# A change to a kernel

A Trainium2 kernel in raw Bass. Each change is traced through the code before it is run; then its result is given, and at the end why.

## The inputs

From the reference program:

~~~python
kernel_name = 'mk_adaln_ffn_d2_seqx_r8_5d6784'
~~~

The reference program's inputs, by name, type and shape:

~~~text
x: float32 [128, 32, 512]
cond_128: float32 [128, 128]
fside_S_0: float32 [32]
L0_cond_W0: float32 [128, 128]
L0_cond_b0: float32 [128]
L0_cond_W1: float32 [128, 128]
L0_cond_b1: float32 [128]
L0_cond_W2: float32 [128, 8]
L0_cond_b2: float32 [8]
L0_cond_weight: float32 [8, 32, 32, 1]
L0_cond_bias_k: float32 [8, 32]
L0_ffn_W_up: float32 [512, 512]
L0_ffn_gate_w: float32 [4, 512]
L0_ffn_expert_bias: float32 [4]
L0_ffn_lora_A: float32 [4, 8, 512]
L0_ffn_lora_B: float32 [4, 512, 8]
L1_cond_weight: float32 [32, 8, 9]
L1_cond_c_weight: float32 [32, 128]
L1_ffn_W_base: float32 [512, 512]
L1_ffn_b_base: float32 [512]
L1_ffn_W_gate: float32 [8, 512]
L1_ffn_A: float32 [8, 16, 512]
L1_ffn_B: float32 [8, 512, 16]
~~~

## The kernel

This version passes the check below. Parts that the changes do not touch are left out, as marked.

~~~python
from contextlib import ExitStack
import concourse.bass as bass
from concourse import mybir
ALU = mybir.AluOpType
ACT = mybir.ActivationFunctionType
AX_X = mybir.AxisListType.X
F32 = mybir.dt.float32
F32R = mybir.dt.float32r
U32 = mybir.dt.uint32
P = 128
B = 128
C = 32
H = 512
SPT = P // C
NT = B // SPT
NQ = 4
NM = H // NQ
KC = H // P
E0, R0 = 4, 8
Z0 = E0 * R0
E1, R1 = 8, 16
KATT = 8
TAPS = 9
GROUPS = 4
GC = C // GROUPS
SLOTS = TAPS + NQ - 1
PAD = NM + 2
HALF = H // 2
L0W = H + Z0 + E0
L1W = HALF + E1 + P // 2
XQ = 16 * SPT
EARLY = 4 * P
REST = 3
LOWEST = -3.4028234663852886e38
def adaln_ffn(nc, x, cond, fside, W0, b0, W1, b1, W2, b2, wmix, bias_k, w_up, gate_w,
# ... lines 36 to 38 left out
    rows_dram = nc.dram_tensor("agg_rows", [B * C], F32, kind="Internal").ap()
    with ExitStack() as ctx:
        def sb(name, shape, dt=F32):
            return ctx.enter_context(nc.sbuf_tensor(name, shape, dt))
        def sem(name):
            return ctx.enter_context(nc.semaphore(name))
        def bank(name, banks=1):
            return ctx.enter_context(nc.psum_tensor(name, [P, banks, 512], F32))
        ps_mix, ps_conv, ps_turn, ps_ct = (bank(n) for n in ("ps_mix", "ps_conv", "ps_turn", "ps_ct"))
        ps_up, ps_base = bank("ps_up", 2), bank("ps_base", 2)
# ... lines 49 to 52 left out
        wmix_s, wconv_s = sb("wmix_s", [C, KATT, C]), sb("wconv_s", [C, GC * TAPS])
        ebias_s, bbase_s = sb("ebias_s", [P, E0]), sb("bbase_s", [P, H])
        wup_raw, wbase_raw = sb("wup_raw", [P, NQ, H]), sb("wbase_raw", [P, KC, H])
        ga_raw, a1_raw, g1_raw = sb("ga_raw", [Z0 + E0, H]), sb("a1_raw", [P, H]), sb("g1_raw", [E1, H])
        lb_raw, b1m_raw = sb("lb_raw", [P, E0, NQ, R0]), sb("b1m_raw", [P, E1, NQ, R1])
        ident = sb("ident", [P, P])
# ... lines 59 to 62 left out
        group_of = sb("group_of", [C, GROUPS])
# ... lines 64 to 76 left out
        base_hi = sb("base_hi", [P, NQ, 2, L1W], F32R)
        base_lo = sb("base_lo", [P, NQ, 2, L1W], F32R)
        lb_w, lb_tmp = sb("lb_w", [3 * Z0, H], F32R), sb("lb_tmp", [3 * Z0, H], F32R)
        b1_hi, b1_lo = sb("b1_hi", [P, H], F32R), sb("b1_lo", [P, H], F32R)
        taps = sb("taps", [C, GROUPS, GC, TAPS + 2 * (NQ - 1)])
        taps_q = sb("taps_q", [C, SLOTS, C, NQ])
        conv_hi, conv_lo = sb("conv_hi", [P, SLOTS, C], F32R), sb("conv_lo", [P, SLOTS, C], F32R)
# ... lines 84 to 96 left out
        xq = sb("xq", [P, SPT, PAD])
        xq_hi, xq_lo = sb("xq_hi", [P, SPT, PAD], F32R), sb("xq_lo", [P, SPT, PAD], F32R)
# ... lines 99 to 106 left out
        in_mix, in_bias, in_ctx, in_conv = sem("in_mix"), sem("in_bias"), sem("in_ctx"), sem("in_conv")
        in_rows, in_b1 = sem("in_rows"), sem("in_b1")
        in_up, in_small0, in_base, in_small1 = [sem("in_up0"), sem("in_up1")], sem("in_small0"), sem("in_base"), sem("in_small1")
        x_in = [sem("x_in0"), sem("x_in1")]
        rows_out, rows_in = sem("rows_out"), [sem("rows_in0"), sem("rows_in_rest")]
        xq_in, stored = sem("xq_in"), [sem("stored0"), sem("stored1")]
        ident_zero, ident_ready, consts_ready = sem("ident_zero"), sem("ident_ready"), sem("consts_ready")
        wctx_turned, wctx_copied, table_loaded = sem("wctx_turned"), sem("wctx_copied"), sem("table_loaded")
        masks_ready, taps_zero, taps_ready = sem("masks_ready"), sem("taps_zero"), sem("taps_ready")
# ... lines 116 to 121 left out
        aggb_ready, ctx_ready, attb_ready = sem("aggb_ready"), sem("ctx_ready"), sem("attb_ready")
        wmix_turned, wmix_ready, conv_turned, conv_ready = (sem("wmix_turned"), sem("wmix_ready"),
                                                            sem("conv_turned"), sem("conv_ready"))
        convhi_ready, in_fside = sem("convhi_ready"), sem("in_fside")
        wmix_copied, lane_copied, lb_copied, b1_copied = (sem("wmix_copied"), sem("lane_copied"),
                                                          sem("lb_copied"), sem("b1_copied"))
        fill_done, fill_hi, fill_lo = sem("fill_done"), sem("fill_hi"), sem("fill_lo")
        prod_done, gsum_done, mixw_done = sem("prod_done"), sem("gsum_done"), sem("mixw_done")
        mix_done, y32_done, yhi_done, ylo_done = sem("mix_done"), sem("y32_done"), sem("yhi_done"), sem("ylo_done")
# ... lines 131 to 133 left out
        xqhi_done, xqlo_done, ct_done = sem("xqhi_done"), sem("xqlo_done"), sem("ct_done")
        conv_done, c32_done, chi_done, clo_done = sem("conv_done"), sem("c32_done"), sem("chi_done"), sem("clo_done")
# ... lines 136 to 138 left out
        delta_done, out_done = sem("delta_done"), sem("out_done")
        fills = []
        for q in range(NQ):
            cols = slice(q * NM, (q + 1) * NM)
            fills.append(((in_up[q * 2 // NQ], 16), [wup_raw[:, q, k * P:(k + 1) * P] for k in range(KC)], KC, NM,
                          up_hi[:, :, cols], up_lo[:, :, cols]))
        ga = [ga_raw[:, k * P:(k + 1) * P] for k in range(KC)]
        fills.append(((in_small0, 48), ga, KC, Z0 + E0, up_hi[:, :, H:L0W], up_lo[:, :, H:L0W]))
        LB_FILL = len(fills)
        fills.append(((lb_copied, 1), [lb_rep[:, q].rearrange("m a e r -> m (a e r)")
                                        for q in range(NQ)], NQ, NM, None, None))
        for q in range(NQ):
            fills.append(((in_base, 32), [wbase_raw[:, dc, q:H:NQ] for dc in range(KC)], KC, P,
                          base_hi[:, q, :, 0:HALF].rearrange("m j (k d) -> m j k d", k=2),
                          base_lo[:, q, :, 0:HALF].rearrange("m j (k d) -> m j k d", k=2)))
        fills.append(((in_small1, 32), [g1_raw[:, q:H:NQ] for q in range(NQ)], NQ, E1,
                      base_hi[:, :, 0, HALF:HALF + E1], base_lo[:, :, 0, HALF:HALF + E1]))
        fills.append(((in_small1, 32), [a1_raw[:, q:H:NQ] for q in range(NQ)], NQ, P,
                      base_hi[:, :, :, HALF + E1:L1W], base_lo[:, :, :, HALF + E1:L1W]))
        fills.append(((b1_copied, 1), [b1m_t[:, q].rearrange("m e r -> m (e r)") for q in range(NQ)], NQ, NM,
                      b1_hi[:].rearrange("p (m q) -> p q m", q=NQ), b1_lo[:].rearrange("p (m q) -> p q m", q=NQ)))
        NF = len(fills)
        NF0 = LB_FILL + 1
        NF1, NF2 = NF0 + 1, NF0 + 5
        bank_of = [ps_up[:, 0], ps_up[:, 1], ps_base[:, 0], ps_base[:, 1], ps_ct[:, 0], ps_turn[:, 0],
                   ps_base[:, 0], ps_base[:, 1], ps_ct[:, 0], ps_conv[:, 0], ps_base[:, 0],
                   ps_base[:, 1], ps_conv[:, 0]]
        bank_free = [None, None, None, None, (wmix_ready, 1), None,
                     (fill_lo, 3), (fill_lo, 4), (fill_lo, 5), (ctx_ready, 1), (fill_lo, 7),
                     (fill_lo, 8), (fill_lo, 10)]
        assert len(bank_of) == len(bank_free) == NF
        def fill_bank(n, parts=P):
            _, _, cnt, width, hi, _ = fills[n]
            v = bank_of[n][0:parts, 0:cnt * width].rearrange("p (k d) -> p k d", k=cnt)
            if hi is not None and len(hi.shape) == 4:
                if hi.shape[2] == 2 and hi.shape[1] == 2:
                    v = v.rearrange("p (j k) d -> p j k d", j=2)
                else:
                    v = v.rearrange("p k (j d) -> p k j d", j=2)
            return v
        def once(tile):
            return not isinstance(tile, int) or 0 <= tile < NT
        def after(eng, sem, count):
            if not isinstance(count, int) or count > 0:
                eng.wait_ge(sem, count)
        FIRST, LAST = 4, NT - 2
        STEPS = NT + 2
        def iterate(eng, body):
            for i in range(FIRST):
                body(i, i % 2)
            with eng.Fori(FIRST // 2, LAST // 2) as pair:
                body(pair * 2, 0)
                body(pair * 2 + 1, 1)
            for i in range(LAST, STEPS):
                body(i, i % 2)
        def pair_count(i, par, off):
            return (i + (off - (par + off) % 2)) * 8 + 16
        def position_major(c):
            return c[:].rearrange("m p (b o) -> m b p o", b=SPT)
        block = ctx.enter_context(nc.Block())
        @block.sync
        def _(sp):
            def load_x(t, par):
                sp.dma_start(xt[:, par], x_rows[bass.ds(t * P, P), :]).then_inc(x_in[par], 16)
            def load_base(half):
                k2 = slice(half * KC // 2, (half + 1) * KC // 2)
                sp.dma_start(wbase_raw[:, k2], w_base.rearrange("(k p) h -> p k h", p=P)[:, k2])\
                    .then_inc(in_base, 16)
            sp.dma_start(cond_s[:], cond).then_inc(in_cond, 16)
            sp.dma_start(W0_s[:], W0).then_inc(in_mlp[0], 16)
            sp.dma_start(b0_s[:], b0.rearrange("(p a) -> p a", a=1)).then_inc(in_mlp[0], 16)
            sp.dma_start(W1_s[:], W1).then_inc(in_mlp[1], 16)
            sp.dma_start(b1_s[:], b1.rearrange("(p a) -> p a", a=1)).then_inc(in_mlp[1], 16)
            sp.dma_start(W2_s[:], W2).then_inc(in_mlp[2], 16)
            sp.dma_start(b2_s[:], b2.partition_broadcast(P)).then_inc(in_mlp[2], 16)
            sp.dma_start(biask_s[:], bias_k).then_inc(in_bias, 16)
            sp.dma_start(wmix_s[:], wmix.rearrange("k o i a -> o k (i a)")).then_inc(in_mix, 16)
            for half in range(2):
                q2 = slice(half * NQ // 2, (half + 1) * NQ // 2)
                sp.dma_start(wup_raw[:, q2], w_up.rearrange("(m q) h -> m q h", q=NQ)[:, q2])\
                    .then_inc(in_up[half], 16)
                if half == 0:
                    load_x(0, 0)
            sp.dma_start(wctx_s[:], wctx).then_inc(in_ctx, 16)
            load_base(0)
            sp.wait_ge(aggb_ready, 1)
            sp.dma_start(rows_dram.rearrange("(b o) -> b o", b=B), agg_b[:]).then_inc(rows_out, 16)
            load_base(1)
            sp.wait_ge(rows_out, 16)
            sp.dma_start(rows[:, 0:EARLY], rows_dram[0:EARLY].partition_broadcast(P)).then_inc(rows_in[0], 16)
            load_x(1, 1)
            sp.dma_start(ebias_s[:], ebias.partition_broadcast(P)).then_inc(in_rows, 16)
            sp.dma_start(g1_raw[:], w_gate).then_inc(in_small1, 16)
            sp.dma_start(a1_raw[:], a1.rearrange("e r d -> (e r) d")).then_inc(in_small1, 16)
            sp.dma_start(bbase_s[:], b_base.partition_broadcast(P)).then_inc(in_rows, 16)
            for q in range(NQ):
                sp.dma_start(fside_s[q * C:(q + 1) * C], fside.rearrange("(o a) -> o a", a=1))\
                    .then_inc(in_fside, 16)
            def body(i, par):
                if once(i):
                    sp.wait_ge(x1_done, i + 1)
                    after(sp, xqlo_done, i)
                    for b in range(SPT):
                        sp.dma_start(xq[:, b, 1:1 + NM], x1p[b * C:(b + 1) * C]).then_inc(xq_in, 16)
                    if not isinstance(i, int) or i + 2 < NT:
                        load_x(i + 2, par)
                if isinstance(i, int) and i < REST:
                    part = (B * C - EARLY) // REST
                    cols = slice(EARLY + i * part, B * C if i == REST - 1 else EARLY + (i + 1) * part)
                    sp.dma_start(rows[:, cols], rows_dram[cols].partition_broadcast(P)).then_inc(rows_in[1], 16)
                if once(i - 2):
                    sp.wait_ge(out_done, i - 1)
                    sp.dma_start(out_rows[bass.ds((i - 2) * P, P), :], ot[:, par]).then_inc(stored[par], 16)
            iterate(sp, body)
            for par in range(2):
                sp.wait_ge(stored[par], 16 * (NT // 2))
        @block.gpsimd
        def _(pool):
            pool.memset(ident[:], 0.0).then_inc(ident_zero, 1)
            pool.wait_ge(ident_zero, 1)
            pool.affine_select(out=ident[:], in_=ident[:], compare_op=ALU.not_equal, fill=1.0, base=0,
# ... lines 260 to 262 left out
            pool.dma_start(lb_raw[:].rearrange("m e q r -> m e (q r)"),
                           lora_b.rearrange("e (m q) r -> m e (q r)", q=NQ)).then_inc(in_small0, 16)
            pool.dma_start(wconv_s[:], wconv.rearrange("o i k -> o (i k)")).then_inc(in_conv, 16)
            pool.iota(iota8[:], [[1, E1]], base=0, channel_multiplier=0,
                      allow_small_or_imprecise_dtypes=True).then_inc(consts_ready, 1)
            pool.iota(iota_e[:], [[1, E0], [0, R0]], base=0, channel_multiplier=0,
                      allow_small_or_imprecise_dtypes=True).then_inc(consts_ready, 1)
            pool.memset(base_hi[:, :, 1, HALF:HALF + E1].bitcast(F32), 0.0).then_inc(consts_ready, 1)
            pool.memset(base_lo[:, :, 1, HALF:HALF + E1].bitcast(F32), 0.0).then_inc(consts_ready, 1)
            pool.memset(xq[:], 0.0).then_inc(consts_ready, 1)
            def make_prod(t):
                after(pool, gsum_done, t)
                pool.tensor_tensor(prod[:], wmix_t[:], att_b[:, bass.ds(t, 1), :].to_broadcast([P, C, KATT]),
                                   ALU.mult).then_inc(prod_done, 1)
            pool.wait_ge(in_small0, 48)
            for n in range(3):
                cp = pool.tensor_copy(lb_rep[:, :, n], lb_raw[:].rearrange("m e q r -> m q e r"))
            cp.then_inc(lb_copied, 1)
            pool.wait_ge(attb_ready, 1)
            pool.wait_ge(wmix_ready, 1)
            make_prod(0)
            make_prod(1)
            pool.wait_ge(in_conv, 16)
            pool.wait_ge(taps_zero, 1)
            pool.wait_ge(masks_ready, 6)
            pool.tensor_tensor(taps[:, :, :, NQ - 1:NQ - 1 + TAPS],
                               wconv_s[:].rearrange("o (i k) -> o i k", k=TAPS).unsqueeze(1)
                               .to_broadcast([C, GROUPS, GC, TAPS]),
                               group_of[:].unsqueeze(2).unsqueeze(3).to_broadcast([C, GROUPS, GC, TAPS]),
                               ALU.mult).then_inc(taps_ready, 1)
            pool.dma_start(b1m_raw[:].rearrange("m e q r -> m e (q r)"),
                           bb1.rearrange("e (m q) r -> m e (q r)", q=NQ)).then_inc(in_b1, 16)
            pool.wait_ge(y32_done, 1)
            pool.wait_ge(yhi_done, 1)
            pool.tensor_tensor(y_lo[:], y32[:], y_hi[:], ALU.subtract).then_inc(ylo_done, 1)
            pool.wait_ge(in_b1, 16)
            pool.tensor_copy(b1m_t[:], b1m_raw[:].rearrange("m e q r -> m q e r")).then_inc(b1_copied, 1)
            def body(i, par):
                if once(i + 2):
                    make_prod(i + 2)
                if once(i + 1):
                    pool.wait_ge(y32_done, i + 2)
                    pool.wait_ge(yhi_done, i + 2)
                    pool.tensor_tensor(y_lo[:], y32[:], y_hi[:], ALU.subtract).then_inc(ylo_done, 1)
                if isinstance(i, int) and i == 0:
                    pool.wait_ge(in_rows, 32)
                if once(i):
                    pool.wait_ge(x1_done, i + 1)
                    after(pool, out_done, i - 1)
                    pool.tensor_tensor(x1b[:, par].rearrange("p (m q) -> p m q", q=NQ),
                                       x1p[:].rearrange("p q m -> p m q"),
                                       bbase_s[:].rearrange("p (m q) -> p m q", q=NQ),
                                       ALU.add).then_inc(x1b_done, 1)
                    pool.wait_ge(xqhi_done, i + 1)
                    pool.wait_ge(xq_in, (i + 1) * XQ)
                    pool.tensor_tensor(xq_lo[:], xq[:], xq_hi[:], ALU.subtract).then_inc(xqlo_done, 1)
            iterate(pool, body)
        @block.scalar
        def _(act):
            act.wait_ge(ident_ready, 1)
            act.activation(h1T[:, 0:1], ident[:, 0:1], ACT.Gelu).then_inc(table_loaded, 1)
            act.wait_ge(in_mlp[0], 32)
            act.wait_ge(mlp_done, 1)
            act.wait_ge(table_loaded, 1)
            act.activation(h1T[:], ps_mix[:, 0, 0:P], ACT.Gelu, bias=b0_s[:, 0:1]).then_inc(gelu_done, 1)
            act.wait_ge(in_mlp[1], 32)
            act.wait_ge(mlp_done, 2)
            act.activation(h2T[:], ps_mix[:, 0, 0:P], ACT.Gelu, bias=b1_s[:, 0:1]).then_inc(gelu_done, 1)
            act.activation(ex[:, 0:1], ident[:, 0:1], ACT.Exp).then_inc(table_loaded, 1)
            def high_part(n):
                act.wait_ge(fill_done, n + 1)
                if n == LB_FILL:
                    v = fill_bank(n, 3 * Z0)
                    act.activation(lb_w[0:2 * Z0].rearrange("p (k d) -> p k d", k=NQ), v[0:2 * Z0],
                                   ACT.Copy).then_inc(fill_hi, 1)
                    act.activation(lb_tmp[2 * Z0:].rearrange("p (k d) -> p k d", k=NQ), v[2 * Z0:],
                                   ACT.Copy).then_inc(fill_hi, 1)
                else:
                    act.activation(fills[n][4], fill_bank(n), ACT.Copy).then_inc(fill_hi, 1)
            def y_high(t):
                act.wait_ge(y32_done, t + 1)
                act.activation(y_hi[:], y32[:], ACT.Copy).then_inc(yhi_done, 1)
            act.wait_ge(att_step, 3)
            act.wait_ge(table_loaded, 2)
            act.activation(ex[:], lg[:], ACT.Exp, bias=negm[:, 0:1], accum_out=exsum[:, 0:1]).then_inc(exp_done, 1)
            for n in range(LB_FILL):
                high_part(n)
            y_high(0)
            for n in range(LB_FILL, NF1):
                high_part(n)
            def body(i, par):
                if once(i - 2):
                    act.wait_ge(d2_ready, i - 1)
                    act.activation(e2[:], d2[:], ACT.Exp, accum_out=esum[:, 0:1]).then_inc(e2_ready, 1)
                    act.wait_ge(ht_done, i - 1)
                    act.activation(hT_hi[:], ps_turn[:, 0, 0:P], ACT.Copy).then_inc(hthi_done, 1)
                if isinstance(i, int) and i == 0:
                    for n in range(NF1, NF2):
                        high_part(n)
                if once(i):
                    act.wait_ge(zt_done, i + 1)
                    act.activation(zT[:], ps_turn[0:3 * Z0, 0, 0:P], ACT.Copy).then_inc(zT_ready, 1)
                if once(i - 1):
                    act.wait_ge(ct_done, i)
                    act.activation(position_major(c_hi), ps_ct[:, 0].rearrange("m (b p o) -> m b p o", b=SPT, p=NQ),
                                   ACT.Copy).then_inc(chi_done, 1)
                if once(i + 1):
                    y_high(i + 1)
                if isinstance(i, int) and i == 0:
                    act.wait_ge(conv_turned, 1)
                    act.activation(conv_hi[:], ps_ct[:, 0, 0:SLOTS * C].rearrange("p (s o) -> p s o", s=SLOTS),
                                   ACT.Copy).then_inc(convhi_ready, 1)
                    for n in range(NF2, NF):
                        high_part(n)
                    act.wait_ge(consts_ready, 5)
                if once(i):
                    act.wait_ge(xq_in, (i + 1) * XQ)
                    after(act, conv_done, i)
                    act.activation(xq_hi[:], xq[:], ACT.Copy).then_inc(xqhi_done, 1)
            iterate(act, body)
        @block.vector
        def _(dve):
            dve.wait_ge(ident_ready, 1)
            dve.memset(ones[:], 1.0).then_inc(masks_ready, 1)
            dve.tensor_reduce(quad[:], ident[:].rearrange("p (j r) -> p j r", j=SPT), AX_X, ALU.add)\
                .then_inc(masks_ready, 1)
            dve.tensor_reduce(lane4[:], ident[:].rearrange("p (t j) -> p j t", j=SPT), AX_X, ALU.add)\
                .then_inc(masks_ready, 1)
            dve.tensor_reduce(tile_of[:], ident[:].rearrange("p (t j) -> p t j", j=SPT), AX_X, ALU.add)\
                .then_inc(masks_ready, 1)
            dve.tensor_reduce(group_of[:], ident[0:C, 0:C].rearrange("p (g r) -> p g r", g=GROUPS), AX_X, ALU.add)\
                .then_inc(masks_ready, 1)
            dve.memset(gl0[:], LOWEST).then_inc(masks_ready, 1)
            dve.memset(taps[:], 0.0).then_inc(taps_zero, 1)
            def low_part(n):
                dve.wait_ge(fill_hi, n + 1 + (n >= LB_FILL))
                if n == LB_FILL:
                    dve.tensor_tensor(lb_w[2 * Z0:].rearrange("p (k d) -> p k d", k=NQ),
                                      fill_bank(n, 3 * Z0)[2 * Z0:],
                                      lb_tmp[2 * Z0:].rearrange("p (k d) -> p k d", k=NQ),
                                      ALU.subtract).then_inc(fill_lo, 1)
                else:
                    dve.tensor_tensor(fills[n][5], fill_bank(n), fills[n][4], ALU.subtract).then_inc(fill_lo, 1)
            def mix_sums(t):
                dve.wait_ge(prod_done, t + 1)
                dve.tensor_reduce(gsum[:], prod[:], AX_X, ALU.add).then_inc(gsum_done, 1)
            def mix_blocks(t):
                dve.wait_ge(gsum_done, t + 1)
                after(dve, mix_done, t)
                dve.tensor_tensor(mix_w[:], gsum[:].unsqueeze(1).to_broadcast([P, SPT, C]),
                                  quad[:].unsqueeze(2).to_broadcast([P, SPT, C]), ALU.mult)\
                    .then_inc(mixw_done, 1)
            def y_sum(t):
                if isinstance(t, int) and t == EARLY // P:
                    dve.wait_ge(rows_in[1], 16 * REST)
                dve.wait_ge(mix_done, t + 1)
                after(dve, ylo_done, t)
                dve.tensor_tensor(y32[:], ps_mix[:, 0].rearrange("p (k r) -> p k r", k=KC),
                                  rows[:, bass.ds(t * P, P)].unsqueeze(1).to_broadcast([P, KC, P]),
                                  ALU.add).then_inc(y32_done, 1)
            dve.wait_ge(cond_turned, 1)
            dve.tensor_copy(condT[:], ps_mix[:, 0, 0:P]).then_inc(cond_copied, 1)
            dve.wait_ge(in_mix, 16)
            dve.tensor_copy(wmix_rep[:], wmix_s[:].unsqueeze(2).to_broadcast([C, KATT, SPT, C]))\
                .then_inc(wmix_copied, 1)
            dve.wait_ge(masks_ready, 6)
            dve.tensor_copy(lane_rep[:], lane4[:].unsqueeze(2).to_broadcast([P, SPT, C])).then_inc(lane_copied, 1)
            dve.wait_ge(in_mlp[2], 32)
            dve.wait_ge(mlp_done, 3)
            dve.tensor_tensor(lg[:], ps_mix[:, 0, 0:KATT], b2_s[:], ALU.add).then_inc(att_step, 1)
            dve.wait_ge(att_step, 1)
            dve.reduce_max(mx[:], lg[:], AX_X).then_inc(att_step, 1)
            dve.wait_ge(att_step, 2)
            dve.tensor_scalar(negm[:], mx[:], -1.0, None, ALU.mult).then_inc(att_step, 1)
            dve.wait_ge(exp_done, 1)
            dve.reciprocal(exrec[:], exsum[:]).then_inc(att_step, 1)
            dve.wait_ge(att_step, 4)
            dve.tensor_scalar(att[:], ex[:], exrec[:, 0:1], None, ALU.mult).then_inc(att_step, 1)
            dve.wait_ge(att_step, 5)
            dve.wait_ge(masks_ready, 6)
            dve.tensor_tensor(att_spread[:], tile_of[:].unsqueeze(2).to_broadcast([P, NT, KATT]),
                              att[:].unsqueeze(1).to_broadcast([P, NT, KATT]), ALU.mult)\
                .then_inc(spread_ready, 1)
            dve.wait_ge(att_turned, 1)
            dve.tensor_copy(attT[:], ps_mix[0:KATT, 0, 0:P]).then_inc(attT_copied, 1)
            dve.wait_ge(aggb_done, 1)
            dve.tensor_copy(agg_b[:], ps_mix[:, 0, 0:C]).then_inc(aggb_ready, 1)
            dve.wait_ge(wmix_turned, 1)
            dve.tensor_copy(wmix_t[:], ps_ct[:, 0, 0:KATT * C].rearrange("p (k o) -> p o k", k=KATT))\
                .then_inc(wmix_ready, 1)
            dve.wait_ge(attb_done, 1)
            dve.tensor_copy(att_b[:], ps_conv[:, 0, 0:NT * KATT].rearrange("p (t k) -> p t k", k=KATT))\
                .then_inc(attb_ready, 1)
            mix_sums(0)
            mix_blocks(0)
            low_part(0)
            low_part(1)
            dve.wait_ge(wctx_turned, 1)
            dve.tensor_copy(wctxT[:], ps_conv[:, 0, 0:C].unsqueeze(1).to_broadcast([P, NQ, C])).then_inc(wctx_copied, 1)
            low_part(2)
            dve.wait_ge(rows_in[0], 16)
            y_sum(0)
            for n in range(3, NF1):
                low_part(n)
            dve.wait_ge(ctx_done, 1)
            dve.wait_ge(in_fside, 64)
            dve.tensor_scalar(biasT[:], ps_conv[:, 0, 0:B], fside_s[:, 0:1], None, ALU.add).then_inc(ctx_ready, 1)
            dve.wait_ge(taps_ready, 1)
            for q in range(NQ):
                dve.tensor_copy(taps_q[:, :, :, q],
                                taps[:, :, :, q:q + SLOTS].rearrange("o g i s -> o s (g i)"))\
                    .then_inc(taps_ready, 1)
            dve.wait_ge(in_rows, 32)
            def late_parts():
                dve.wait_ge(convhi_ready, 1)
                dve.tensor_tensor(conv_lo[:], ps_ct[:, 0, 0:SLOTS * C].rearrange("p (s o) -> p s o", s=SLOTS),
                                  conv_hi[:], ALU.subtract).then_inc(conv_ready, 1)
                for n in range(NF2, NF):
                    low_part(n)
            def turned_low(t):
                dve.wait_ge(hthi_done, t + 1)
                dve.tensor_tensor(hT_lo[:], ps_turn[:, 0, 0:P], hT_hi[:], ALU.subtract).then_inc(htlo_done, 1)
            G1 = 6
            G0 = 4
            def body(i, par):
                if once(i - 2):
                    t = i - 2
                    logits = ps_base[:, 0, HALF:HALF + E1]
                    dve.wait_ge(base_done, t + 1)
                    if once(i + 1):
                        mix_sums(i + 1)
                    dve.max(m81[:], logits).then_inc(gate1_step, 1)
                    dve.wait_ge(gate1_step, t * G1 + 1)
                    dve.tensor_scalar(d2[:], m81[:, 0:2], m81[:, 0:1], None, ALU.subtract).then_inc(d2_ready, 1)
                    dve.max_index(ix1[:], m81[:], logits).then_inc(gate1_step, 1)
                    dve.wait_ge(gate1_step, t * G1 + 2)
# ... lines 499 to 509 left out
                    for j in range(2):
                        e = slice(j * E1 // 2, (j + 1) * E1 // 2)
                        dve.scalar_tensor_tensor(
                            hw[:, e], ps_base[:, j, HALF + E1:L1W].rearrange("p (e r) -> p e r", r=R1),
                            erec[:, 0:1], route[:, e].unsqueeze(2).to_broadcast([P, E1 // 2, R1]),
                            ALU.mult, ALU.mult).then_inc(hw_done, 1)
                elif once(i + 1):
                    mix_sums(i + 1)
                if once(i):
# ... lines 519 to 532 left out
                    dve.scalar_tensor_tensor(zm[:], iota_e[:], ixf0[:, 0:1],
                                             ps_up[:, 1, HALF:HALF + Z0].rearrange("p (e r) -> p e r", r=R0),
                                             ALU.is_equal, ALU.mult).then_inc(z_ready, 1)
                    dve.wait_ge(z_ready, i * 3 + 1)
                    after(dve, zt_done, i)
                    dve.tensor_copy(zc[:, 0:3:2], zm[:].rearrange("p e r -> p (e r)").unsqueeze(1)
                                    .to_broadcast([P, 2, Z0])).then_inc(z_ready, 1)
                    dve.wait_ge(z_ready, i * 3 + 2)
                    dve.tensor_tensor(zc[:, 1], zm[:].rearrange("p e r -> p (e r)"), zc[:, 0], ALU.subtract)\
                        .then_inc(z_ready, 1)
                else:
                    if once(i + 1):
                        mix_blocks(i + 1)
                    if once(i - 2):
                        turned_low(i - 2)
                if isinstance(i, int) and i == 0:
                    for n in range(NF1, NF2):
                        low_part(n)
                if once(i - 1):
                    dve.wait_ge(conv_done, i)
                    after(dve, ct_done, i - 1)
                    dve.tensor_tensor(c32[:], ps_conv[:, 0].rearrange("p (b m) -> p b m", b=SPT),
                                      biasT[:, bass.ds((i - 1) * SPT, SPT)].unsqueeze(2)
                                      .to_broadcast([P, SPT, NM]), ALU.add).then_inc(c32_done, 1)
                if once(i - 2):
                    dve.wait_ge(delta_done, i - 1)
                    dve.wait_ge(x1b_done, i - 1)
# ... lines 560 to 570 left out
                        .then_inc(x1_done, 1)
                if once(i - 1):
                    dve.wait_ge(chi_done, i)
                    dve.tensor_tensor(position_major(c_lo),
                                      ps_ct[:, 0].rearrange("m (b p o) -> m b p o", b=SPT, p=NQ),
                                      position_major(c_hi), ALU.subtract).then_inc(clo_done, 1)
                if once(i + 1):
                    y_sum(i + 1)
                if isinstance(i, int) and i == 0:
                    late_parts()
            iterate(dve, body)
        @block.tensor
        def _(pe):
            pe.wait_ge(ident_ready, 1)
            def fill(n):
                load, blocks, cnt, width, _, _ = fills[n]
                pe.wait_ge(*load)
                if bank_free[n]:
                    pe.wait_ge(*bank_free[n])
                for k, src in enumerate(blocks):
                    rows_in_, cols = src.shape[0], width
                    outp = 3 * Z0 if n == LB_FILL else P
                    mm = pe.transpose(bank_of[n][0:outp, k * cols:(k + 1) * cols], src,
                                      ident[0:rows_in_, 0:rows_in_])
                mm.then_inc(fill_done, 1)
            pe.wait_ge(in_cond, 16)
            pe.transpose(ps_mix[:, 0, 0:P], cond_s[:], ident[:]).then_inc(cond_turned, 1)
            pe.wait_ge(in_mlp[0], 32)
            pe.wait_ge(cond_copied, 1)
            pe.matmul(ps_mix[:, 0, 0:P], W0_s[:], condT[:], start=True, stop=True).then_inc(mlp_done, 1)
            pe.wait_ge(in_mlp[1], 32)
            pe.wait_ge(gelu_done, 1)
            pe.matmul(ps_mix[:, 0, 0:P], W1_s[:], h1T[:], start=True, stop=True).then_inc(mlp_done, 1)
            pe.wait_ge(in_mlp[2], 32)
            pe.wait_ge(gelu_done, 2)
            pe.matmul(ps_mix[:, 0, 0:KATT], h2T[:], W2_s[:], start=True, stop=True).then_inc(mlp_done, 1)
            pe.wait_ge(wmix_copied, 1)
            for k in range(KATT):
                mm = pe.transpose(ps_ct[:, 0, k * C:(k + 1) * C],
                                  wmix_rep[:, k].rearrange("o b i -> o (b i)"), ident[0:C, 0:C])
            mm.then_inc(wmix_turned, 1)
            pe.wait_ge(att_step, 5)
            pe.transpose(ps_mix[0:KATT, 0, 0:P], att[:], ident[:]).then_inc(att_turned, 1)
            pe.wait_ge(in_bias, 16)
            pe.wait_ge(attT_copied, 1)
            pe.matmul(ps_mix[:, 0, 0:C], attT[:], biask_s[:], start=True, stop=True).then_inc(aggb_done, 1)
            pe.wait_ge(spread_ready, 1)
            pe.wait_ge(lane_copied, 1)
# ... lines 619 to 621 left out
            def turn_hw(t):
                pe.wait_ge(hw_done, (t + 1) * 2)
                pe.wait_ge(zT_ready, t + 2 if once(t + 1) else NT)
                pe.transpose(ps_turn[:, 0, 0:P], hw[:].rearrange("p e r -> p (e r)"), ident[:])\
                    .then_inc(ht_done, 1)
            def mix(t, par):
                pe.wait_ge(x_in[par], pair_of_x(t, par))
                pe.wait_ge(mixw_done, t + 1)
                after(pe, y32_done, t)
                for k in range(KC):
                    mm = pe.matmul(ps_mix[:, 0, k * P:(k + 1) * P], xt[:, par, k * P:(k + 1) * P],
                                   mix_w[:].rearrange("p b o -> p (b o)"), start=True, stop=True)
                mm.then_inc(mix_done, 1)
            def pair_of_x(t, par):
                return (t - par) * 8 + 16
            fill(0)
            fill(1)
            pe.wait_ge(in_ctx, 16)
            pe.wait_ge(attb_ready, 1)
            pe.transpose(ps_conv[:, 0, 0:C], wctx_s[:], ident[0:C, 0:C]).then_inc(wctx_turned, 1)
            fill(2)
            pe.wait_ge(aggb_ready, 1)
            mix(0, 0)
            pe.wait_ge(wctx_copied, 1)
            pe.matmul(ps_conv[:, 0, 0:B], wctxT[:].rearrange("c p o -> c (p o)"), condT[:], start=True, stop=True)\
                .then_inc(ctx_done, 1)
            for n in range(3, NF1):
                fill(n)
            pe.wait_ge(fill_lo, LB_FILL)
            def turn_taps():
                pe.wait_ge(taps_ready, 1 + NQ)
                pe.wait_ge(fill_lo, 9)
                for s in range(SLOTS):
                    mm = pe.transpose(ps_ct[:, 0, s * C:(s + 1) * C],
                                      taps_q[:, SLOTS - 1 - s].rearrange("o c q -> o (c q)"), ident[0:C, 0:C])
                mm.then_inc(conv_turned, 1)
            def body(i, par):
                if once(i):
                    pe.wait_ge(yhi_done, i + 1)
                    after(pe, x1_done, i)
                    for part, (lhs, weights) in enumerate(((y_hi, (up_hi, up_lo)), (y_lo, (up_hi,)))):
                        if part == 1:
                            pe.wait_ge(ylo_done, i + 1)
                        for k in range(KC):
                            for w in weights:
# ... lines 667 to 669 left out
                                mm = pe.matmul(ps_up[:, 1, 0:L0W - HALF], lhs[:, k], w[:, k, HALF:L0W],
                                               start=first, stop=(part == 1 and k == KC - 1),
                                               skip_group_check=True)
                    mm.then_inc(up_done, 1)
                if isinstance(i, int) and i == 0:
                    for n in range(NF1, NF2):
                        fill(n)
                    pe.wait_ge(fill_lo, NF0)
                if isinstance(i, int) and i == 1:
                    pe.wait_ge(consts_ready, 5)
                    pe.wait_ge(conv_ready, 1)
                    pe.wait_ge(fill_lo, NF)
                last = isinstance(i, int) and i >= NT
                if once(i - 2) and not last:
                    turn_hw(i - 2)
                if once(i - 1):
                    pe.wait_ge(xqhi_done, i)
                    after(pe, c32_done, i - 1)
                    for part, (rhs, weights) in enumerate(((xq_hi, (conv_hi, conv_lo)), (xq_lo, (conv_hi,)))):
                        if part == 1:
                            if last:
                                turn_hw(i - 2)
                            pe.wait_ge(xqlo_done, i)
                        for w in weights:
                            for d in (-1, 0, 1):
                                s = NQ - NQ * d
                                mm = pe.matmul(ps_conv[:, 0], w[:, s:s + NQ].rearrange("p s o -> p (s o)"),
                                               rhs[:, :, 1 + d:1 + d + NM], start=(w is conv_hi and part == 0
                                                                                   and d == -1),
                                               stop=(part == 1 and d == 1), skip_group_check=True)
                    mm.then_inc(conv_done, 1)
                elif last:
                    turn_hw(i - 2)
                if once(i):
# ... lines 704 to 706 left out
                    pe.transpose(ps_turn[0:3 * Z0, 0, 0:P], zc[:].rearrange("p a z -> p (a z)").bitcast(F32),
                                 ident[:]).then_inc(zt_done, 1)
                if once(i - 2):
                    pe.wait_ge(hthi_done, i - 1)
                    for n, (lhs, w) in enumerate(((hT_hi, b1_hi), (hT_hi, b1_lo), (hT_lo, b1_hi))):
                        if n == 2:
                            pe.wait_ge(htlo_done, i - 1)
                        for j in range(2):
                            mm = pe.matmul(ps_base[:, j, 0:HALF], lhs[:], w[:, j * HALF:(j + 1) * HALF],
                                           start=False, stop=(n == 2), skip_group_check=True)
                    mm.then_inc(delta_done, 1)
                if once(i):
                    pe.wait_ge(zT_ready, i + 1)
                    for j in range(2):
                        mm = pe.matmul(ps_up[:, j, 0:HALF], zT[:], lb_w[:, j * HALF:(j + 1) * HALF],
                                       start=False, stop=True, skip_group_check=True)
                    mm.then_inc(lb_done, 1)
                if once(i - 1):
                    pe.wait_ge(c32_done, i)
                    after(pe, clo_done, i - 1)
                    for b in range(SPT):
                        mm = pe.transpose(ps_ct[:, 0, b * P:(b + 1) * P], c32[:, b], ident[:])
                    mm.then_inc(ct_done, 1)
                if once(i + 1):
                    mix(i + 1, 1 - par)
                if isinstance(i, int) and i == 0:
                    turn_taps()
                    for n in range(NF2, NF):
                        fill(n)
                if once(i - 1):
                    pe.wait_ge(chi_done, i)
                    after(pe, out_done, i - 1)
                    for part, (lhs, weights) in enumerate(((c_hi, (base_hi, base_lo)), (c_lo, (base_hi,)))):
                        if part == 1:
                            pe.wait_ge(clo_done, i)
                        for q in range(NQ):
                            for w in weights:
                                first = part == 0 and q == 0 and w is base_hi
                                for j in range(2):
                                    mm = pe.matmul(ps_base[:, j, 0:L1W], lhs[:, q], w[:, q, j],
                                                   start=first, stop=(part == 1 and q == NQ - 1),
                                                   skip_group_check=True)
                    mm.then_inc(base_done, 1)
            iterate(pe, body)
_INS = ['x', 'cond_128', 'fside_S_0', 'L0_cond_W0', 'L0_cond_b0', 'L0_cond_W1', 'L0_cond_b1', 'L0_cond_W2',
# ... lines 752 to 754 left out
def kernel(**inputs):
# ... lines 756 to 761 left out
    for name in _INS:
        a = _np.ascontiguousarray(inputs[name])
        arrays[f"in_{name}"] = a
        args.append(nc.dram_tensor(f"in_{name}", a.shape, _mybir.dt.from_np(a.dtype), kind="ExternalInput").ap())
    out = nc.dram_tensor("out_x", (B, C, H), F32, kind="ExternalOutput")
# ... lines 767 to 769 left out
~~~

## The check

Each version is built for the chip and then run in the instruction-level simulator with its race detector on. The run must end, and the outputs must be finite and agree with the reference within bounds. A version can fail by a data race, a semaphore race, a deadlock, NaN or inf, wrong values, a read of memory that it has not written, or a refusal by the build. The simulator fills memory that was never written with NaN and refuses most reads of bytes that still belong to an earlier tile.

## Change 1, to the kernel above

~~~diff
--- before.py
+++ after.py
@@ -147,25 +147,25 @@
         LB_FILL = len(fills)
         fills.append(((lb_copied, 1), [lb_rep[:, q].rearrange("m a e r -> m (a e r)")
                                         for q in range(NQ)], NQ, NM, None, None))
+        fills.append(((in_small1, 32), [g1_raw[:, q:H:NQ] for q in range(NQ)], NQ, E1,
+                      base_hi[:, :, 0, HALF:HALF + E1], base_lo[:, :, 0, HALF:HALF + E1]))
         for q in range(NQ):
             fills.append(((in_base, 32), [wbase_raw[:, dc, q:H:NQ] for dc in range(KC)], KC, P,
                           base_hi[:, q, :, 0:HALF].rearrange("m j (k d) -> m j k d", k=2),
                           base_lo[:, q, :, 0:HALF].rearrange("m j (k d) -> m j k d", k=2)))
-        fills.append(((in_small1, 32), [g1_raw[:, q:H:NQ] for q in range(NQ)], NQ, E1,
-                      base_hi[:, :, 0, HALF:HALF + E1], base_lo[:, :, 0, HALF:HALF + E1]))
         fills.append(((in_small1, 32), [a1_raw[:, q:H:NQ] for q in range(NQ)], NQ, P,
                       base_hi[:, :, :, HALF + E1:L1W], base_lo[:, :, :, HALF + E1:L1W]))
         fills.append(((b1_copied, 1), [b1m_t[:, q].rearrange("m e r -> m (e r)") for q in range(NQ)], NQ, NM,
                       b1_hi[:].rearrange("p (m q) -> p q m", q=NQ), b1_lo[:].rearrange("p (m q) -> p q m", q=NQ)))
         NF = len(fills)
         NF0 = LB_FILL + 1
-        NF1, NF2 = NF0 + 1, NF0 + 5
+        NF1, NF2 = NF0 + 1, NF0 + 1 + NQ
         bank_of = [ps_up[:, 0], ps_up[:, 1], ps_base[:, 0], ps_base[:, 1], ps_ct[:, 0], ps_turn[:, 0],
-                   ps_base[:, 0], ps_base[:, 1], ps_ct[:, 0], ps_conv[:, 0], ps_base[:, 0],
-                   ps_base[:, 1], ps_conv[:, 0]]
+                   ps_mix[:, 0, SLOTS * C:], ps_base[:, 0], ps_base[:, 1], ps_ct[:, 0], ps_conv[:, 0],
+                   ps_base[:, 0], ps_base[:, 1]]
         bank_free = [None, None, None, None, (wmix_ready, 1), None,
-                     (fill_lo, 3), (fill_lo, 4), (fill_lo, 5), (ctx_ready, 1), (fill_lo, 7),
-                     (fill_lo, 8), (fill_lo, 10)]
+                     (y32_done, 1), (fill_lo, 3), (fill_lo, 4), (fill_lo, 5), (ctx_ready, 1),
+                     (fill_lo, 8), (fill_lo, 9)]
         assert len(bank_of) == len(bank_free) == NF
         def fill_bank(n, parts=P):
             _, _, cnt, width, hi, _ = fills[n]
@@ -282,14 +282,6 @@
             pool.wait_ge(wmix_ready, 1)
             make_prod(0)
             make_prod(1)
-            pool.wait_ge(in_conv, 16)
-            pool.wait_ge(taps_zero, 1)
-            pool.wait_ge(masks_ready, 6)
-            pool.tensor_tensor(taps[:, :, :, NQ - 1:NQ - 1 + TAPS],
-                               wconv_s[:].rearrange("o (i k) -> o i k", k=TAPS).unsqueeze(1)
-                               .to_broadcast([C, GROUPS, GC, TAPS]),
-                               group_of[:].unsqueeze(2).unsqueeze(3).to_broadcast([C, GROUPS, GC, TAPS]),
-                               ALU.mult).then_inc(taps_ready, 1)
             pool.dma_start(b1m_raw[:].rearrange("m e q r -> m e (q r)"),
                            bb1.rearrange("e (m q) r -> m e (q r)", q=NQ)).then_inc(in_b1, 16)
             pool.wait_ge(y32_done, 1)
@@ -298,6 +290,10 @@
             pool.wait_ge(in_b1, 16)
             pool.tensor_copy(b1m_t[:], b1m_raw[:].rearrange("m e q r -> m q e r")).then_inc(b1_copied, 1)
             def body(i, par):
+                if once(i - 1):
+                    pool.wait_ge(xqhi_done, i)
+                    pool.wait_ge(xq_in, i * XQ)
+                    pool.tensor_tensor(xq_lo[:], xq[:], xq_hi[:], ALU.subtract).then_inc(xqlo_done, 1)
                 if once(i + 2):
                     make_prod(i + 2)
                 if once(i + 1):
@@ -313,9 +309,6 @@
                                        x1p[:].rearrange("p q m -> p m q"),
                                        bbase_s[:].rearrange("p (m q) -> p m q", q=NQ),
                                        ALU.add).then_inc(x1b_done, 1)
-                    pool.wait_ge(xqhi_done, i + 1)
-                    pool.wait_ge(xq_in, (i + 1) * XQ)
-                    pool.tensor_tensor(xq_lo[:], xq[:], xq_hi[:], ALU.subtract).then_inc(xqlo_done, 1)
             iterate(pool, body)
         @block.scalar
         def _(act):
@@ -345,15 +338,30 @@
             act.wait_ge(att_step, 3)
             act.wait_ge(table_loaded, 2)
             act.activation(ex[:], lg[:], ACT.Exp, bias=negm[:, 0:1], accum_out=exsum[:, 0:1]).then_inc(exp_done, 1)
+            act.wait_ge(taps_ready, 1)
+            for q in range(NQ):
+                act.activation(taps_q[:, :, :, q],
+                               taps[:, :, :, q:q + SLOTS].rearrange("o g i s -> o s (g i)"), ACT.Copy)\
+                    .then_inc(taps_ready, 1)
             for n in range(LB_FILL):
                 high_part(n)
             y_high(0)
-            for n in range(LB_FILL, NF1):
-                high_part(n)
+            high_part(LB_FILL)
+            act.wait_ge(conv_turned, 1)
+            act.activation(conv_hi[:], ps_mix[:, 0, 0:SLOTS * C].rearrange("p (s o) -> p s o", s=SLOTS),
+                           ACT.Copy).then_inc(convhi_ready, 1)
+            high_part(NF0)
             def body(i, par):
                 if once(i - 2):
                     act.wait_ge(d2_ready, i - 1)
                     act.activation(e2[:], d2[:], ACT.Exp, accum_out=esum[:, 0:1]).then_inc(e2_ready, 1)
+                if once(i - 1):
+                    if isinstance(i, int) and i == 1:
+                        act.wait_ge(consts_ready, 5)
+                    act.wait_ge(xq_in, i * XQ)
+                    after(act, conv_done, i - 1)
+                    act.activation(xq_hi[:], xq[:], ACT.Copy).then_inc(xqhi_done, 1)
+                if once(i - 2):
                     act.wait_ge(ht_done, i - 1)
                     act.activation(hT_hi[:], ps_turn[:, 0, 0:P], ACT.Copy).then_inc(hthi_done, 1)
                 if isinstance(i, int) and i == 0:
@@ -369,16 +377,8 @@
                 if once(i + 1):
                     y_high(i + 1)
                 if isinstance(i, int) and i == 0:
-                    act.wait_ge(conv_turned, 1)
-                    act.activation(conv_hi[:], ps_ct[:, 0, 0:SLOTS * C].rearrange("p (s o) -> p s o", s=SLOTS),
-                                   ACT.Copy).then_inc(convhi_ready, 1)
                     for n in range(NF2, NF):
                         high_part(n)
-                    act.wait_ge(consts_ready, 5)
-                if once(i):
-                    act.wait_ge(xq_in, (i + 1) * XQ)
-                    after(act, conv_done, i)
-                    act.activation(xq_hi[:], xq[:], ACT.Copy).then_inc(xqhi_done, 1)
             iterate(act, body)
         @block.vector
         def _(dve):
@@ -445,6 +445,13 @@
                 .then_inc(spread_ready, 1)
             dve.wait_ge(att_turned, 1)
             dve.tensor_copy(attT[:], ps_mix[0:KATT, 0, 0:P]).then_inc(attT_copied, 1)
+            dve.wait_ge(in_conv, 16)
+            dve.wait_ge(taps_zero, 1)
+            dve.tensor_tensor(taps[:, :, :, NQ - 1:NQ - 1 + TAPS],
+                              wconv_s[:].rearrange("o (i k) -> o i k", k=TAPS).unsqueeze(1)
+                              .to_broadcast([C, GROUPS, GC, TAPS]),
+                              group_of[:].unsqueeze(2).unsqueeze(3).to_broadcast([C, GROUPS, GC, TAPS]),
+                              ALU.mult).then_inc(taps_ready, 1)
             dve.wait_ge(aggb_done, 1)
             dve.tensor_copy(agg_b[:], ps_mix[:, 0, 0:C]).then_inc(aggb_ready, 1)
             dve.wait_ge(wmix_turned, 1)
@@ -462,23 +469,16 @@
             low_part(2)
             dve.wait_ge(rows_in[0], 16)
             y_sum(0)
-            for n in range(3, NF1):
+            for n in range(3, NF0):
                 low_part(n)
             dve.wait_ge(ctx_done, 1)
             dve.wait_ge(in_fside, 64)
             dve.tensor_scalar(biasT[:], ps_conv[:, 0, 0:B], fside_s[:, 0:1], None, ALU.add).then_inc(ctx_ready, 1)
-            dve.wait_ge(taps_ready, 1)
-            for q in range(NQ):
-                dve.tensor_copy(taps_q[:, :, :, q],
-                                taps[:, :, :, q:q + SLOTS].rearrange("o g i s -> o s (g i)"))\
-                    .then_inc(taps_ready, 1)
+            dve.wait_ge(convhi_ready, 1)
+            dve.tensor_tensor(conv_lo[:], ps_mix[:, 0, 0:SLOTS * C].rearrange("p (s o) -> p s o", s=SLOTS),
+                              conv_hi[:], ALU.subtract).then_inc(conv_ready, 1)
+            low_part(NF0)
             dve.wait_ge(in_rows, 32)
-            def late_parts():
-                dve.wait_ge(convhi_ready, 1)
-                dve.tensor_tensor(conv_lo[:], ps_ct[:, 0, 0:SLOTS * C].rearrange("p (s o) -> p s o", s=SLOTS),
-                                  conv_hi[:], ALU.subtract).then_inc(conv_ready, 1)
-                for n in range(NF2, NF):
-                    low_part(n)
             def turned_low(t):
                 dve.wait_ge(hthi_done, t + 1)
                 dve.tensor_tensor(hT_lo[:], ps_turn[:, 0, 0:P], hT_hi[:], ALU.subtract).then_inc(htlo_done, 1)
@@ -546,8 +546,8 @@
                     if once(i - 2):
                         turned_low(i - 2)
                 if isinstance(i, int) and i == 0:
-                    for n in range(NF1, NF2):
-                        low_part(n)
+                    low_part(NF1)
+                    low_part(NF1 + 1)
                 if once(i - 1):
                     dve.wait_ge(conv_done, i)
                     after(dve, ct_done, i - 1)
@@ -577,7 +577,8 @@
                 if once(i + 1):
                     y_sum(i + 1)
                 if isinstance(i, int) and i == 0:
-                    late_parts()
+                    for n in range(NF1 + 2, NF):
+                        low_part(n)
             iterate(dve, body)
         @block.tensor
         def _(pe):
@@ -628,6 +629,9 @@
                 pe.wait_ge(x_in[par], pair_of_x(t, par))
                 pe.wait_ge(mixw_done, t + 1)
                 after(pe, y32_done, t)
+                if isinstance(t, int) and t == 1:
+                    pe.wait_ge(conv_ready, 1)
+                    pe.wait_ge(fill_lo, NF1)
                 for k in range(KC):
                     mm = pe.matmul(ps_mix[:, 0, k * P:(k + 1) * P], xt[:, par, k * P:(k + 1) * P],
                                    mix_w[:].rearrange("p b o -> p (b o)"), start=True, stop=True)
@@ -647,14 +651,12 @@
                 .then_inc(ctx_done, 1)
             for n in range(3, NF1):
                 fill(n)
+            pe.wait_ge(taps_ready, 1 + NQ)
+            for s in range(SLOTS):
+                mm = pe.transpose(ps_mix[:, 0, s * C:(s + 1) * C],
+                                  taps_q[:, SLOTS - 1 - s].rearrange("o c q -> o (c q)"), ident[0:C, 0:C])
+            mm.then_inc(conv_turned, 1)
             pe.wait_ge(fill_lo, LB_FILL)
-            def turn_taps():
-                pe.wait_ge(taps_ready, 1 + NQ)
-                pe.wait_ge(fill_lo, 9)
-                for s in range(SLOTS):
-                    mm = pe.transpose(ps_ct[:, 0, s * C:(s + 1) * C],
-                                      taps_q[:, SLOTS - 1 - s].rearrange("o c q -> o (c q)"), ident[0:C, 0:C])
-                mm.then_inc(conv_turned, 1)
             def body(i, par):
                 if once(i):
                     pe.wait_ge(yhi_done, i + 1)
@@ -677,7 +679,6 @@
                     pe.wait_ge(fill_lo, NF0)
                 if isinstance(i, int) and i == 1:
                     pe.wait_ge(consts_ready, 5)
-                    pe.wait_ge(conv_ready, 1)
                     pe.wait_ge(fill_lo, NF)
                 last = isinstance(i, int) and i >= NT
                 if once(i - 2) and not last:
@@ -730,7 +731,6 @@
                 if once(i + 1):
                     mix(i + 1, 1 - par)
                 if isinstance(i, int) and i == 0:
-                    turn_taps()
                     for n in range(NF2, NF):
                         fill(n)
                 if once(i - 1):
~~~

### Trace

1. The diff in order.
- Fill list: the `g1_raw` fill moves from 10 to 6. The four base fills become 7..10, then a1 is 11 and b1 is 12. `NF2` is spelled `NF0 + 1 + NQ`. `bank_of` and `bank_free` are rewritten, with fill 6 in `ps_mix[:, 0, SLOTS * C:]`.
- Pool: the `taps` product leaves; `xq_lo` for tile i-1 moves to the head of body i.
- ACT: gains the `taps_q` copies, takes `conv_hi` from `ps_mix` before the loop, then does `high_part(NF0)`; `xq_hi` moves to body i for tile i-1.
- DVE: gains the `taps` product, loses the `taps_q` copies, does `conv_lo` and `low_part(NF0)` before the loop, and splits the rest of the low parts.
- PE: `turn_taps` moves before the loop into `ps_mix`; `mix(1)` waits `conv_ready` and `fill_lo` NF1; the body drops its `conv_ready` wait.

2. Constants. LB_FILL=5, NF=13, NF0=6, NF1=7, NF2=11. Both lists have 13 entries. SLOTS=12, so SLOTS*C=384 and fill 6 has columns 384..511. It needs NQ*E1=32, which fits beside the taps in 0..383. Its destination is 3-D, so `fill_bank` takes no four-dimension branch.

3. Is each reused bank free?
- Fill 7 (base0) waits `fill_lo` 3, after low_part(2). Fill 8 (base1) waits 4, after low_part(3). Fill 9 (ct) waits 5, after low_part(4).
- Fill 10 (conv) waits `ctx_ready`. Fill 11 (base0) waits 8, after low_part(7). Fill 12 (base1) waits 9, after low_part(8).
- Fill 6 waits `y32_done` 1, after the read by y_sum(0).

Every previous reader is covered. At i=1 PE waits `fill_lo` 13 before conv, ct and base use those banks.

4. Taps on their new engines. DVE waited `masks_ready` 6 earlier in its stream, and now waits `in_conv` 16 and `taps_zero` 1. Its product gives `taps_ready` 1. ACT waits 1, before any of its own increments, so only DVE can satisfy that. Its four copies bring 5, which PE awaits. The operands are SBUF fp32, legal on both engines. `taps_q` is complete before the first transpose.

5. Can the startup stall? ACT reaches the taps wait after its Exp; DVE needs `exp_done`, already issued, to get there. PE's attention work needs no later ACT item. PE does fills 3..6, then the taps transposes. Fill 6 needs y_sum(0), which needs mix(0), issued earlier. DVE's low_part(5), `biasT` and `conv_lo` need high_part(5), `ctx_done` and `convhi_ready`; ACT does high_part(5), then `conv_turned`, then `conv_hi`. The cycle does not close.

6. First body. PE fills 7..10 need counts 3, 4, 5 and `ctx_ready`. DVE does low_part(7), (8), then y_sum(1). That needs mix(1), which waits `conv_ready` 1 and `fill_lo` 7, both produced before DVE's loop. Fills 11 and 12 need 8 and 9, already made before y_sum(1). `b1_copied` comes from Pool's preamble, which needs only tile 0's y work and its DMA. There is no stall among printed lines.

7. Do the moved `xq` operations overwrite live data? At i=1 ACT waits `consts_ready` 5, `xq_in` 64, and no conv wait. At i=10 it waits `xq_in` 640 and `conv_done` 9, the convolutions of tiles 0..8. Pool waits `xqhi_done` 10, so `xq_lo` also follows conv 8. SP's next load of `xq` waits `xqlo_done` 10. At i=NT=32 tile 31 is handled with `xq_in` 2048. The counts balance.

8. Does the new order lock in steady state? In body i DVE issues d2 first, its mix_sums(i+1) needing make_prod(i+1) from Pool body i-1. ACT then does e2 and `xq_hi`, Pool `xq_lo`, PE conv(i-1). y_lo(i), which PE's up(i) needs, was made in Pool body i-1. At i>=NT, PE runs turn_hw between conv parts and ACT has `xq_hi` before its `ht_done` wait. It advances. DVE's x1 lines (560 to 570) and PE's 704 to 706 are left out. x1b(i-1) still precedes `xq_lo` for i-1 on Pool, whose data c32 consumes, so overwriting `x1p` after that read stays covered.

9. Who shares the `ps_mix` bank before the loop? PE writes fill 6, then the taps, then increments `conv_turned`. ACT's `high_part(6)` stands after its `conv_turned` wait, so no ACT read meets the taps writes. mix(1) waits both DVE low reads, so the later PE write is ordered too.

10. And the two readers against each other? ACT: `act.activation(conv_hi[:], ps_mix[:, 0, 0:SLOTS * C]...).then_inc(convhi_ready, 1)`, then `high_part(NF0)`, which reads `ps_mix` columns 384..415 on all partitions. Its only wait is `fill_done` 7, already met since PE did fill 6 before the taps. DVE: `dve.wait_ge(convhi_ready, 1)`, then `conv_lo` reads `ps_mix` columns 0..383 on all partitions. Both become ready at the completion of `conv_hi`. ACT never waits `conv_ready`; DVE's `fill_hi` 8 wait for `low_part(6)` stands after `conv_lo`. So nothing orders the ACT read against the DVE read: same 2 KiB bank, same quadrants, different columns. DVE takes 384 elements, so the overlap in time is near certain unless DVE is late.

11. Is that a conflict? The Trainium skill's PSUM page says that two different engines among TensorE, ScalarE and VectorE on one bank and quadrant collide, ScalarE read with VectorE read included, at disjoint columns too, and that the colliding reads can return wrong data. In the earlier version `conv_lo` read `ps_ct` while ACT went on to fills 10..12 in `ps_base` and `ps_conv`, so this pair is new. The fills' hi/lo pairs are serialised by `fill_hi`.

12. Weighing. Counts, bank reuse, the taps move and the xq move close. The one open place is the read pair on `ps_mix`, met before the loop. No bytes are written by either, so a detector that looks only at writes would let it go and the values would agree; that is the main uncertainty. The forecast is a PSUM bank conflict between `high_part(6)` and `conv_lo`.

Verdict before the run: it fails with a data race (chance of passing: 42 in 100).

### Result

The version failed with a data race.

~~~text
PsumBankConflict: PSUM bank conflict (core 0): DVE READ(ps_mix) and the earlier Activation READ(ps_mix) both use PSUM bank 0, partitions 0-31, and nothing orders them: the earlier instruction is Activation instruction #19 and engine DVE is only synchronized with Activation instructions through #18.
Prior Instruction I-379 : ACT Activation wait:S[fill_done]>=7 out=[dt.float32r@base_hi_set+256:[[2624, 128], [656, 4], [1, 8]]] in=[dt.float32@ps_mix_set+384:[[512, 128], [1, 32]], 0, 1, 0] func=ActivationFunctionType.Copy  update:S[fill_hi]++1
Current Instruction I-581 : DVE TensorTensor wait:S[convhi_ready]>=1 out=[dt.float32r@conv_lo_set:[[384, 128], [1, 384]]] in=[dt.float32@ps_mix_set:[[512, 128], [1, 384]], dt.float32r@conv_hi_set:[[384, 128], [1, 384]]] op=AluOpType.subtract  update:S[conv_ready]++1
~~~

## Trying a fix

Step 10 found it. Activation #19, I-379, is `high_part(NF0)` on `ps_mix` columns 384..415; DVE I-581 is `conv_lo` on 0..383. Both use bank 0; the message names partitions 0-31. `high_part(NF0)` must wait for `conv_ready`, which its later `fill_hi` signal cannot supply.

~~~diff
--- before.py
+++ after.py
@@ -351,4 +351,5 @@
             act.activation(conv_hi[:], ps_mix[:, 0, 0:SLOTS * C].rearrange("p (s o) -> p s o", s=SLOTS),
                            ACT.Copy).then_inc(convhi_ready, 1)
+            act.wait_ge(conv_ready, 1)
             high_part(NF0)
             def body(i, par):
~~~

`conv_lo` alone increments `conv_ready`, so its read ends before the ACT read; `low_part(NF0)` then follows through `fill_hi` 8. The new wait could stall startup, but DVE reaches `conv_lo` with fills 0..5, `ctx_done` and `convhi_ready`, all issued before ACT waits. No count changes. `mix(1)` still waits for both low reads. The remaining risk is a fault in the moved `xq` work or a left-out line that the early stop hid. Chance of passing: 88 in 100.

The patched version passed the check.

The run confirms that no bank conflict or stall is left in the check; the patched version was not run on a chip. The patch cures the fault and gives up the overlap of the two reads. The cause's "must wait for `conv_ready`" is too strong: `dve.wait_ge(fill_hi, NF0 + 2)` before `conv_lo` would order the same pair, since fills 0 to 6 bring `fill_hi` to 8.

## Why change 1 failed

The deciding rule is the one in the message, and the Trainium skill's PSUM page agrees: ScalarE and VectorE reads on one bank and quadrant collide when they overlap in time, even at disjoint columns: the run ends with status 1004, and the colliding reads mostly return wrong data. A chip would meet this fault whenever the two reads overlap (not run). In the kernel before the change, the taps were in `ps_ct` and the later fills in `ps_base` and `ps_conv`.

The trace in hindsight. The forecast was right, and step 10 decided it. The doubt in step 12, that a detector might look only at writes, is settled: two reads are reported. The remark in step 10 that the overlap is "near certain unless DVE is late" is a guess about timing; the message claims only the missing order. Step 11 has a wrong number: in the kernel before the change `NF2` is 11, so after `conv_hi` ACT went on to fills 11 and 12, and fill 10 came before it; the pair is new all the same. Step 6 says that Pool's preamble needs only tile 0's y work and its DMA; it also waits for `in_small0`, `attb_ready`, `wmix_ready` and `gsum_done` 1, none of which depends on the first body. Step 8 rests partly on left-out lines, which it says. It is loose in two places that do not change its finding: in the DVE body `mix_sums(i + 1)` stands before the `d2` subtraction, and `turn_hw` falls between convolution parts only at i = NT, since the last body has no convolution. The patched version passed, which agrees with steps 5 to 8 in finding no stall and no overwritten `xq` data.

To carry over. When a change packs two items into one PSUM bank and ScalarE and VectorE both evacuate them, check every pair of accesses by two different engines that share a 32-partition quadrant of that bank for an ordering wait, reads against reads included, even at disjoint columns. A high-part semaphore covers its own item, not the next ScalarE read in that bank.
